# A change to a kernel

A Trainium2 kernel in raw Bass. Each change is traced through the code before it is run; then its result is given, and at the end why.

## The inputs

The reference program's inputs, by name, type and shape:

~~~text
x: float32 [16, 64, 256]
ctx_2048: float32 [16, 64, 256]
L0_xattn_wq: float32 [256, 256]
L0_xattn_bq: float32 [256]
L0_xattn_wkv: float32 [512, 256]
L0_xattn_bkv: float32 [512]
L0_xattn_wp: float32 [256, 256]
L0_xattn_bp: float32 [256]
L0_ffn_gate_weight: float32 [8, 256]
L0_ffn_gate_w: float32 [8, 176, 256]
L0_ffn_up_w: float32 [8, 176, 256]
L0_ffn_down_w: float32 [8, 256, 176]
L0_ffn_sh_gate_w: float32 [352, 256]
L0_ffn_sh_up_w: float32 [352, 256]
L0_ffn_sh_down_w: float32 [256, 352]
L1_xattn_Wq: float32 [256, 2048]
L1_xattn_Wk: float32 [256, 2048]
L1_xattn_Wv: float32 [256, 2048]
L1_xattn_Wo: float32 [2048, 256]
L1_ffn_W: float32 [256, 256]
L1_ffn_b: float32 [256]
L1_ffn_lora_A: float32 [8, 16, 256]
L1_ffn_lora_B: float32 [8, 256, 16]
L1_ffn_gate_w: float32 [8, 256]
L1_ffn_gate_b: float32 [8]
L2_xattn_Wh: float32 [2, 128, 128]
L2_xattn_wg_w: float32 [256, 256]
L2_xattn_wo_w: float32 [256, 256]
L2_xattn_gn_gamma: float32 [256]
L2_xattn_gn_beta: float32 [256]
L2_ffn_Wg: float32 [256, 8]
L2_ffn_W1: float32 [8, 256, 704]
L2_ffn_W3: float32 [8, 256, 704]
L2_ffn_W2: float32 [8, 704, 256]
L3_ffn_W_q: float32 [256, 128]
L3_ffn_keys: float32 [2, 64, 64]
L3_ffn_down_embed: float32 [512, 256]
L3_ffn_up_embed: float32 [512, 256]
L3_ffn_gate_w: float32 [256, 1024]
L3_ffn_up_w: float32 [256, 1024]
L3_ffn_down_w: float32 [1024, 256]
~~~

## The kernel

This version passes the check below. Parts that the changes do not touch are left out, as marked.

~~~python
import itertools
from contextlib import ExitStack, contextmanager
import concourse.bass as bass
import numpy as np
from concourse import mybir
F32 = mybir.dt.float32
I32 = mybir.dt.int32
U32 = mybir.dt.uint32
ALU = mybir.AluOpType
ACT = mybir.ActivationFunctionType
AX = mybir.AxisListType
P = 128
T = 1024
D = 256
KB = D // P
NT = T // P
# ... lines 17 to 23 left out
EXPERTS = 8
TILES = 2 * T // P + EXPERTS - 1
# ... lines 26 to 31 left out
        self.eng, self.sem, self.passed, self.base, self.n = eng, sem, passed, 0, 0
# ... lines 33 to 54 left out
class Core:
    def __init__(self, nc, ctx, dram):
        self.nc, self.ctx, self.dram = nc, ctx, dram
# ... lines 58 to 60 left out
    def sb(self, name, shape, dt=F32):
        return self.ctx.enter_context(self.nc.sbuf_tensor(name, shape, dt))
    def sem(self, name):
        return self.ctx.enter_context(self.nc.semaphore(name))
# ... lines 65 to 79 left out
    def take(self, *dims, dt=F32, rows=P):
        n = int(np.prod(dims))
        assert self.at + n <= self.width, (self.at, n, self.width)
        ap = self.buf[0:rows, self.at:self.at + n]
        self.at += n
        if dt != F32:
            ap = ap.bitcast(dt)
        if len(dims) > 1:
            names = "abcde"[:len(dims)]
            ap = ap.rearrange(f"p ({' '.join(names)}) -> p {' '.join(names)}",
                              **{c: d for c, d in zip(names[1:], dims[1:])})
        return ap
def bc(ap, axis, n):
    shape = list(ap.shape)
    return ap.unsqueeze(axis).broadcast_to(shape[:axis] + [n] + shape[axis:])
# ... lines 95 to 112 left out
    k.zeros = k.sb("zeros", [P, P])
    k.half = k.sb("half", [P, 1])
    k.strip8 = k.sb("strip8", [P, 4])
    k.strip1 = k.sb("strip1", [P, 4])
    k.col8 = k.sb("col8", [P, 4, 32])
    k.strips = k.sb("strips", [P, 2, 4, 4])
    k.strip_ok = k.sem("strip_ok")
    k.bank = k.ctx.enter_context(nc.psum_tensor("bank", [P, 8, 512], F32))
    k.big = k.sb("big", [P, 38200])
# ... lines 122 to 125 left out
    k.moe, k.moe_at = None, None
# ... lines 127 to 139 left out
def constants(k):
    def pool(e):
# ... lines 142 to 150 left out
        e.memset(k.zeros[:, :], 0.0).then_inc(k.const, 1)
# ... lines 152 to 190 left out
def ln_stats_dve(e, k, ch, t, p):
    ch.step_fixed(e.bn_stats(k.st[p][:, :], k.X[:, t, :]))
    ch.step(e.bn_aggr(k.mv[p][:, :], k.st[p][:, :]))
    e.tensor_scalar(k.ve[p][:, :], k.mv[p][:, 1:2], LN_EPS, None, ALU.add).then_inc(k.ln_var, 1)
# ... lines 195 to 211 left out
def ln_tiles_dve(e, k, ch, at0, free=None, then=None):
# ... lines 213 to 230 left out
        ins = e.transpose(k.bank[:, b, kb * P:(kb + 1) * P], k.xs[p][:, kb * P:(kb + 1) * P],
                          k.ident[:, :])
    ins.then_inc(k.xt_ps, 1)
def ln_copy_act(e, k, at, dst, b):
    e.wait_ge(k.xt_ps, at + 1 + CREDIT)
    e.copy(dst, k.bank[:, b, 0:D].rearrange("p (k m) -> p k m", k=KB)).then_inc(k.xt_sb, 1)
def qdq_dve(e, ch, src, dst, s3):
    am, s, rs = s3[:, 0:1], s3[:, 1:2], s3[:, 2:3]
    ch.step(e.tensor_reduce(am, src, AX.X, ALU.max, apply_absolute_value=True))
# ... lines 240 to 245 left out
def mm(e, out, pairs, start=True, stop=True):
    for n, (a, b) in enumerate(pairs):
        ins = e.matmul(out, a, b, start=start and n == 0, stop=stop and n == len(pairs) - 1)
    return ins
def attention_qdq(k, l):
    H, HD = 16, 16
    HP, RG, R = H // 2, 4, 32
    at0 = 8 * l
    done0 = LOADED + 8 * l
    A = Arena(k.arena_buf, 16200)
    W = Arena(k.early, 3472)
# ... lines 257 to 273 left out
    S = {n: k.sem("a0_" + n) for n in per_tile + ("wq_ld", "wk_ld", "wp_ld", "w_dq", "w_ps", "w_sb", "hd", "p_sb",
                                                 "pt_ps", "pt_sb")}
# ... lines 276 to 334 left out
    def dve(e):
        ch = k.chain(e, "dve")
# ... lines 337 to 343 left out
        def maxima(t):
            p = t % 2
            e.wait_ge(S["s_ps"], t + 1)
            s = k.bank[:, SC:SC + RG, 0:4 * SEQ].rearrange("p r (h m) -> p r h m", m=SEQ)
            m = mx[p].rearrange("p (r h) -> p r h", r=RG)
            ch.step(e.tensor_reduce(m, s, AX.X, ALU.max))
            e.tensor_tensor(pr[p], s, bc(m, 3, SEQ), ALU.subtract).then_inc(S["d_sb"], 1)
# ... lines 351 to 358 left out
        def result(t):
            e.wait_ge(S["y_ps"], t + 1)
# ... lines 361 to 371 left out
        e.tensor_tensor(bkm, bc(odd, 1, KB), bc(bqk[:, 2:4], 2, 2), ALU.mult).then_inc(S["hd"], 1)
# ... lines 373 to 390 left out
    def act(e):
        def weights(w, b):
            e.wait_ge(S["w_ps"], w + 1)
            e.copy(wT[w], k.bank[:, b, :].rearrange("p (k m) -> p k m", k=KB)).then_inc(S["w_sb"], 1)
# ... lines 395 to 414 left out
        def exps(t):
            e.wait_ge(S["d_sb"], t + 1)
            for r in (0, 2):
                e.activation(pr[t % 2][:, r:r + 2], pr[t % 2][:, r:r + 2], ACT.Exp, scale=float(HD) ** -0.5)\
                    .then_inc(S["p_sb"], 1)
# ... lines 420 to 424 left out
        def values(t):
            e.wait_ge(S["v_ps"], t + 1)
            e.wait_ge(k.masks, masks0 + 11)
            if t >= 2:
                e.wait_ge(S["o_ps"], t - 1)
            for c in (0, 1):
                ins = e.copy(vbd[t % 2][half(c), :, :, c, 0:HD],
                             k.bank[half(c), V, 0:D].rearrange("p (b h d) -> p b h d", b=2, d=HD))
            ins.then_inc(S["v_cp"], 1)
        def out_rows(t):
            e.wait_ge(S["ot_ps"], t + 1)
            e.copy(oT[t % 2], k.bank[:, TO, 0:D].rearrange("p (k m) -> p k m", k=KB)).then_inc(S["ot_sb"], 1)
# ... lines 437 to 456 left out
    def pe(e):
        bank = k.bank
# ... lines 459 to 485 left out
        def values(t):
            if t >= 3:
                e.wait_ge(k.x_tile, done0 + t - 2)
            if t >= 1:
                e.wait_ge(S["v_cp"], t)
            for b in (0, 1):
                for kb in range(KB):
                    for c in (0, 1):
                        ins = e.matmul(bank[half(c), V, b * P:(b + 1) * P],
                                       k.CTXT[:, kb, t * P + b * SEQ:t * P + (b + 1) * SEQ],
                                       wv[:, kb, c * P:(c + 1) * P], start=kb == 0, stop=kb == KB - 1)
            ins.then_inc(S["v_ps"], 1)
# ... lines 498 to 534 left out
        def result(t):
# ... lines 536 to 539 left out
            mm(e, bank[:, V, D:2 * D], [(oT[t % 2][:, kb], wT[1][:, kb]) for kb in range(KB)]).then_inc(S["y_ps"], 1)
# ... lines 541 to 585 left out
def experts(k, l, F, chunk, row, base, shared_expert, prefix):
    E = EXPERTS
# ... lines 588 to 601 left out
    A = Arena(k.big[:, low:3384], 3384 - low)
# ... lines 603 to 615 left out
    A = Arena(k.big[:, low:3384], 3384 - low)
# ... lines 617 to 619 left out
    if shared_expert:
        A = Arena(k.big[:, 3384:16200], 16200 - 3384)
# ... lines 622 to 624 left out
        FS, FB = 352, (128, 128, 96)
# ... lines 626 to 635 left out
    if k.moe_at is None:
        S = {n: k.sem("m_" + n) for n in MOE_SEMS}
        k.moe, k.moe_at = S, {n: 0 for n in MOE_SEMS}
    S, start = k.moe, dict(k.moe_at)
    ends = dict(gate_ld=16 * (1 + 4 * shared_expert), wts=16 * 2 * E, xn_st=16 * NT, lg_ps=NT, mx=1, ex=1, mk=1, cnt=1,
                hot=2, inv_ps=1, inv_sb=1, inv_t=1, inv=1, eid=1, xgt_ps=TILES, xgt_sb=TILES, gu_ps=TILES, hs=TILES, h_sb=TILES,
                ht_ps=TILES, ht_act=TILES, ht_dve=TILES * (NB > 4), y_ps=TILES, y_sb=TILES, ga0=16 * NT, ga1=16 * NT,
                sh_ps=6, sh_s=6, sh_u=6, sh_h=6, shy_ps=NT, shy=NT)
    ends.update({f"xg{q}": 16 * len(range(q, TILES, RING)) for q in range(RING)})
    ends.update({f"y_st{q}": 16 * len(range(q, TILES, YS)) for q in range(YS)})
    k.moe_at = {n: start[n] + ends[n] for n in MOE_SEMS}
# ... lines 647 to 652 left out
    def after(e, name, n):
        e.wait_ge(S[name], start[name] + n)
    def tell(ins, name, n=1):
# ... lines 656 to 676 left out
    def pool(e):
        for t in range(NT):
            ln_rstd_pool(e, k, at0 + t, t % 2)
        if shared_expert:
            for n in range(6):
                after(e, "sh_u", n + 1)
                both = sh[0:FB[n % 3], n // 3, n % 3]
                tell(e.tensor_tensor(both, both, sg[n % 2][0:FB[n % 3]], ALU.mult), "sh_h")
        after(e, "inv", 1)
        after(e, "xn_st", 16 * NT)
        for s in range(TILES):
            if s >= RING:
                after(e, "xgt_ps", s - RING + 1)
            tell(e.indirect_dma_start(xg[:, s % RING], None, xn_d, bass.IndirectOffsetOnAxis(ap=inv[:, s:s + 1], axis=0)),
# ... lines 691 to 693 left out
        for t in range(NT):
            if t >= 2:
                e.wait_ge(k.x_tile, done0 + t - 1)
            for q in (0, 1):
                tell(e.indirect_dma_start(ya[:, 2 * (t % 2) + q], None, yg_d,
                                          bass.IndirectOffsetOnAxis(ap=idx[:, q, t:t + 1], axis=0)), f"ga{t % 2}", 16)
    def dve(e):
        ch = k.chain(e, "dve")
        for t in (0, 1):
            ln_stats_dve(e, k, ch, t, t)
# ... lines 704 to 706 left out
        for t in range(NT):
# ... lines 708 to 711 left out
            if t + 2 < NT:
                ln_stats_dve(e, k, ch, t + 2, p)
# ... lines 714 to 716 left out
        tell(e.tensor_tensor(LG, lg, bc(mxr, 2, E), ALU.subtract), "mx")
        after(e, "ex", 1)
        ch.step(e.tensor_reduce(smr, EX, AX.X, ALU.add))
        ch.step(e.reciprocal(rir, smr))
        ch.step(e.tensor_tensor(EX, EX, bc(rir, 2, E), ALU.mult))
        if shared_expert:
            ch.step(e.tensor_reduce(GS, EX.rearrange("p t (g e) -> p t g e", g=4), AX.X, ALU.max))
            rank_dve(e, ch, k, GM, GS, 4, ra, rb)
            ch.step(e.tensor_tensor(EX.rearrange("p t (g e) -> p t g e", g=4),
                                    EX.rearrange("p t (g e) -> p t g e", g=4), bc(GM, 3, 2), ALU.mult))
# ... lines 727 to 729 left out
        if not shared_expert:
            ch.step(e.tensor_reduce(smr, W8, AX.X, ALU.add))
            ch.step(e.reciprocal(rir, smr))
            ch.step(e.tensor_tensor(W8, W8, bc(rir, 2, E), ALU.mult))
# ... lines 734 to 736 left out
        for n, d in enumerate((1, 2, 4)):
# ... lines 738 to 741 left out
        for n, d in enumerate((1, 2, 4)):
# ... lines 743 to 747 left out
        ch.step(e.tensor_tensor(PRE, PRE, bc(bx, 1, NT), ALU.add))
# ... lines 749 to 756 left out
        ch.step(e.tensor_tensor(slot, bc(pt, 3, TILES), bc(bc(k.slot_no[:, :], 1, NT), 1, 2), ALU.is_equal))
        ch.step(e.tensor_tensor(slot, slot, bc(bc(k.token_no[:, :], 2, TILES), 1, 2), ALU.mult))
        for q in (0, 1):
            tell(e.tensor_tensor(hot[:, q], bc(pr[:, q], 2, P), bc(k.row_no[:, :], 1, NT), ALU.is_equal), "hot")
        after(e, "inv_ps", 1)
        tell(e.tensor_copy(invT[0:TILES], k.bank[0:TILES, INV, 0:P]), "inv_sb")
        after(e, "inv_t", 1)
        tell(e.tensor_copy(inv, k.bank[:, INV, P:P + TILES]), "inv")
        for d, w in ((pos[:, 0], wA), (pos[:, 1], wB)):
            ch.step(e.tensor_tensor(CN, DM, bc(d, 2, E), ALU.is_equal))
            ch.step(e.tensor_tensor(CN, CN, W8, ALU.mult))
            ch.step(e.tensor_reduce(w, CN, AX.X, ALU.add))
        ch.step(e.tensor_tensor(eq, bc(bend, 1, TILES), bc(k.slot_no[:, :], 2, E), ALU.is_le))
# ... lines 770 to 793 left out
        def result(s):
            after(e, "y_ps", s + 1)
# ... lines 796 to 798 left out
        for s in range(TILES):
# ... lines 800 to 804 left out
        for s in range(TILES - 1 - LAG, TILES):
# ... lines 806 to 812 left out
    def act(e):
        for t in range(NT):
# ... lines 815 to 818 left out
            e.copy(dst, k.bank[:, TURN + t % 2, 0:D].rearrange("p (k m) -> p k m", k=KB)).then_inc(k.xt_sb, 1)
        def shared(n):
# ... lines 821 to 825 left out
            tell(e.copy(sh[0:m, n // 3, n % 3], k.bank[0:m, b + 1, :]), "sh_u")
        after(e, "mx", 1)
        tell(e.activation(EX, LG, ACT.Exp), "ex")
# ... lines 829 to 831 left out
        def rows(s):
# ... lines 833 to 835 left out
            tell(e.copy(xgT[s % 2], k.bank[:, XT[s % 2], 0:D].rearrange("p (k m) -> p k m", k=KB)), "xgt_sb")
# ... lines 837 to 843 left out
        def turned(s):
            after(e, "ht_ps", s + 1)
            if s >= 1 + LAG:
                after(e, "y_ps", s - LAG)
            n = min(NB, 4)
            tell(e.copy(hT[s % 2][0:row, 0:n], k.bank[0:row, HT[s % 2], 0:n * P].rearrange("p (b m) -> p b m", m=P)),
# ... lines 850 to 855 left out
        for s in range(TILES + LAG):
            if s < TILES:
                gate(s)
            if s + 1 < TILES and not LAG:
# ... lines 860 to 862 left out
            if s + 1 < TILES and LAG:
# ... lines 864 to 866 left out
        for s in range(TILES - 1, TILES):
            store(s)
    def pe(e):
        bank = k.bank
# ... lines 871 to 878 left out
        def shared_down(t):
# ... lines 880 to 885 left out
            tell(mm(e, bank[:, SHY[t % 2], 0:D],
                    [(sh[0:n, t // 4, b, t % 4 * P:(t % 4 + 1) * P], shd[0:n, b]) for b, n in enumerate(FB)]), "shy_ps")
# ... lines 888 to 914 left out
        for q in (0, 1):
            after(e, "hot", q + 1)
            for t in range(NT):
                ins = e.matmul(bank[0:TILES, INV, 0:P], slot[:, q, t], hot[:, q, t], start=q == 0 and t == 0,
# ... lines 919 to 921 left out
        tell(e.transpose(bank[:, INV, P:P + TILES], invT[0:TILES], k.ident[0:TILES, 0:TILES]), "inv_t")
# ... lines 923 to 942 left out
        def gate_up(s):
# ... lines 944 to 946 left out
            for c in range(2 * NC):
# ... lines 948 to 951 left out
                if c == 0 and s + 1 < TILES:
# ... lines 953 to 964 left out
        def down(s):
# ... lines 966 to 973 left out
            tell(ins, "y_ps")
        place(0)
        turn(0)
        for s in range(TILES + 1 + LAG):
            if s < TILES:
                gate_up(s)
            if LAG and 1 <= s <= TILES:
# ... lines 981 to 983 left out
            if s + 1 < TILES:
                turn(s + 1)
            if not LAG and s < TILES:
# ... lines 987 to 990 left out
def attention_wide(k, l):
    H, HD = 16, 128
# ... lines 993 to 995 left out
    A = Arena(k.arena_buf, 16200)
# ... lines 997 to 1006 left out
    A = Arena(k.big[:, 8000:16200], 8200)
    kT = [A.take(T) for _ in range(FIRST)]
    v = [A.take(NT, HD) for _ in range(FIRST)]
    S = {n: k.sem("a2_" + n) for n in
         ("w0", "w1", "w2", "w3", "o0", "o1", "f_ps", "f_sb", "s_ps", "d_sb", "p_sb", "pb", "qk_ps", "qk_sb", "v_ps", "v_sb", "pt_ps",
          "pt_act", "pt_dve", "wo_ps", "wo_sb", "c_ps", "c_sb")}
    wsem, osem = [S["w0"], S["w1"], S["w2"], S["w3"]], [S["o0"], S["o1"]]
    g = k.dram
    masks0 = k.count_masks(1)
    QK0, VB, TB, CB, SB_ = 0, 2, 2, 4, 6
# ... lines 1017 to 1042 left out
    def dve(e):
        ch = k.chain(e, "dve")
        e.sem_inc(S["wo_sb"], 2)
        for t in (0, 1):
            ln_stats_dve(e, k, ch, t, t)
        for t in range(NT):
            ln_norm_dve(e, k, at0 + t, t, t % 2).then_inc(k.ln_out, 1)
            if t + 2 < NT:
                ln_stats_dve(e, k, ch, t + 2, t % 2)
# ... lines 1052 to 1058 left out
        def softmax(h):
# ... lines 1060 to 1062 left out
            e.tensor_tensor(s_sb, s, bc(mx, 2, SEQ), ALU.subtract).then_inc(S["d_sb"], 1)
# ... lines 1064 to 1066 left out
            e.tensor_tensor(pb[0:64, :, 0], s_sb[0:64], bc(ri[0:64], 2, SEQ), ALU.mult)
            e.tensor_tensor(pb[64:128, :, 1], s_sb[64:128], bc(ri[64:128], 2, SEQ), ALU.mult).then_inc(S["pb"], 1)
# ... lines 1069 to 1073 left out
        def pT_copy(h):
            e.wait_ge(S["pt_ps"], h + 1)
            e.tensor_copy(pT[:, 4:8], k.bank[:, TB + 1, :].rearrange("p (t m) -> p t m", m=P))\
# ... lines 1077 to 1091 left out
    def act_first(e):
        for h in range(FIRST):
            e.wait_ge(S["f_ps"], 2 * h + 1)
            e.copy(v[h], k.bank[:, first_bank(2 * h):first_bank(2 * h) + 2, :].rearrange("p b (t d) -> p (b t) d", d=HD))\
                .then_inc(S["f_sb"], 1)
            e.wait_ge(S["f_ps"], 2 * h + 2)
            e.copy(kT[h], k.bank[:, first_bank(2 * h + 1):first_bank(2 * h + 1) + 2, :].rearrange("p b n -> p (b n)"))\
                .then_inc(S["f_sb"], 1)
    def act(e):
        for t in range(NT):
            ln_copy_act(e, k, at0 + t, k.XNT[:, :, t * P:(t + 1) * P], t % 2)
        def qk_copy(h):
            for n in range(2 if h < FIRST else 4):
# ... lines 1105 to 1107 left out
                else:
                    ins = e.copy(kT[h % FIRST][:, (n - 2) * HALF:(n - 1) * HALF], k.bank[:, QK0 + n % 2, :])
# ... lines 1110 to 1113 left out
        def rest(h):
            e.wait_ge(S["pt_ps"], h + 1)
            e.copy(pT[:, 0:4], k.bank[:, TB, :].rearrange("p (t m) -> p t m", m=P)).then_inc(S["pt_act"], 1)
            e.wait_ge(S["c_ps"], h + 1)
            e.copy(cT, k.bank[:, CB:CB + 2, :].rearrange("p b n -> p (b n)")).then_inc(S["c_sb"], 1)
# ... lines 1119 to 1127 left out
    def values(e, h, b):
        for t in range(NT):
            ins = mm(e, k.bank[:, b + t // 4, (t % 4) * HD:(t % 4 + 1) * HD],
                     [(k.CTXT[:, kb, t * P:(t + 1) * P], w3[h % FIRST][:, 2, kb]) for kb in range(KB)])
        return ins
    def pe_first(e):
        for h in range(FIRST):
            e.wait_ge(wsem[h], 16)
            for n in (2 * h, 2 * h + 1):
# ... lines 1137 to 1139 left out
                if n % 2 == 0:
                    ins = values(e, h, b)
# ... lines 1142 to 1146 left out
    def pe(e):
        bank = k.bank
# ... lines 1149 to 1152 left out
        def project(h):
# ... lines 1154 to 1160 left out
            if h >= FIRST:
                values(e, h, VB).then_inc(S["v_ps"], 1)
        def scores(h):
            e.wait_ge(S["qk_sb"], qk_at(h + 1) + 2)
            for t in range(NT):
                for b in (0, 1):
                    c = slice((2 * t + b) * SEQ, (2 * t + b + 1) * SEQ)
# ... lines 1168 to 1170 left out
        def turn_p(h):
            e.wait_ge(S["pb"], h + 1)
            for t in range(NT):
                ins = e.transpose(bank[:, TB + t // 4, (t % 4) * P:(t % 4 + 1) * P],
# ... lines 1175 to 1214 left out
        self.sem, self.names = sem, names
# ... lines 1216 to 1223 left out
def lora_mixture(k, l):
    E, R = EXPERTS, 16
    at0, done0 = 8 * l, LOADED + 8 * l
    A = Arena(k.arena_buf, 16200)
    W = Arena(k.late[:, 2100:4100], 2000)
    ga = W.take(KB, E + E * R)
# ... lines 1230 to 1233 left out
    ex = [A.take(1, E) for _ in (0, 1)]
# ... lines 1235 to 1237 left out
    xa = [A.take(E, R) for _ in (0, 1)]
    xaT = [A.take(P) for _ in (0, 1)]
    tmp = [A.take(D) for _ in (0, 1)]
    ld = k.sem("l3_ld")
# ... lines 1242 to 1244 left out
    g = k.dram
    def sp(e):
        for dst, src in ((ga, g["l3_ga"]), (wt, g["l3_w"]), (lb, g["l3_b"]),
                         (bias, g["l3_bias"].partition_broadcast(P)), (gb, g["l3_gb"].partition_broadcast(P))):
            e.dma_start(dst, src).then_inc(ld, 16)
# ... lines 1250 to 1253 left out
    def dve(e):
        ch = k.chain(e, "dve")
        e.wait_ge(ld, 16 * 5)
        def body(i, ahead):
            for p in (0, 1):
# ... lines 1259 to 1261 left out
                dve_.done(e.tensor_scalar(ex[p][:, 0], lg[p][:, 0], m1[p], None, ALU.subtract))
                rank_dve(e, ch, k, mk[p], lg[p], E, ra, rb)
            for p in (0, 1):
                act_.wait(e, i, p, "exp")
                ch.step(e.tensor_tensor(ex[p], ex[p], mk[p], ALU.mult))
                ch.step(e.tensor_reduce(m1[p], ex[p], AX.X, ALU.add))
                ch.step(e.reciprocal(m1[p], m1[p]))
                ch.step(e.tensor_scalar(ex[p][:, 0], ex[p][:, 0], m1[p], None, ALU.mult))
                dve_.done(e.tensor_tensor(xa[p], k.bank[:, 4 * p + 1, E:E + E * R].rearrange("p (e r) -> p e r", r=R),
                                          bc(ex[p][:, 0], 2, R), ALU.mult))
# ... lines 1272 to 1279 left out
    def act(e):
        for i in tiles(e):
            for p in (0, 1):
                ln_copy_act(e, k, i * 2 + (at0 + p), k.xT[p][:, :, :], 4 * p)
            for p in (0, 1):
                dve_.wait(e, i, p, "shift")
                act_.done(e.activation(ex[p], ex[p], ACT.Exp))
            for p in (0, 1):
                pe_.wait(e, i, p, "turn")
                act_.done(e.copy(xaT[p], k.bank[:, 4 * p + 3, 0:P]))
    def pe(e):
        bank = k.bank
        e.wait_ge(ld, 16 * 5)
        for i in tiles(e):
# ... lines 1294 to 1296 left out
            for p in (0, 1):
                e.wait_ge(k.xt_sb, i * 2 + (at0 + p + 1 + CREDIT))
                pe_.done(mm(e, bank[:, 4 * p + 1, 0:E + E * R], [(k.xT[p][:, kb], ga[:, kb]) for kb in range(KB)]))
# ... lines 1300 to 1307 left out
def retention(k, l):
    H, HD = 2, 128
    at0, done0 = 8 * l, LOADED + 8 * l
    A = Arena(k.arena_buf, 16200)
    W = Arena(k.late[:, 4100:6900], 2800)
# ... lines 1313 to 1324 left out
    ld = k.sem("r4_ld")
# ... lines 1326 to 1335 left out
    SB_ = 3
    g = k.dram
    def sp(e):
        for dst, src in ((wh, g["r4_wh"]), (wg, g["r4_wg"]), (wo, g["r4_wo"]), (dn, g["r4_decay"]),
                         (gam, g["r4_gamma"].partition_broadcast(P)), (bet, g["r4_beta"].partition_broadcast(P))):
            e.dma_start(dst, src).then_inc(ld, 16)
# ... lines 1342 to 1354 left out
    def dve(e):
        ch = k.chain(e, "dve")
        e.wait_ge(ld, 16 * 6)
        def body(i, ahead):
            for p in (0, 1):
                pe_.wait(e, i, p, "qk")
                dve_.done(e.tensor_copy(kd[p], bc(k.bank[:, 4 * p + 2, 0:2 * P]
# ... lines 1362 to 1397 left out
    def act(e):
        for i in tiles(e):
            for p in (0, 1):
                ln_copy_act(e, k, i * 2 + (at0 + p), k.xT[p][:, :, :], 4 * p)
            for p in (0, 1):
                pe_.wait(e, i, p, "qk")
                act_.done(e.copy(qs[p], k.bank[:, 4 * p + 1, 0:2 * P].rearrange("p (h m) -> p h m", h=H)))
        for i in tiles(e):
            for p in (0, 1):
                pe2.wait(e, i, p, "turn")
                act2.done(e.copy(yT[p], k.bank[:, 4 * p + 1, 0:D].rearrange("p (k m) -> p k m", k=KB)))
    def pe(e):
        bank = k.bank
        e.wait_ge(ld, 16 * 6)
        S = bank[:, SB_, 0:H * SEQ]
        e.matmul(S, k.zeros[:, 0:P], k.zeros[:, 0:H * SEQ], start=True, stop=False)
# ... lines 1414 to 1439 left out
        e.matmul(S, k.zeros[:, 0:P], k.zeros[:, 0:H * SEQ], start=False, stop=True).then_inc(one, 1)
# ... lines 1441 to 1460 left out
        for i in range(NT // 2 - 1):
            project(i)
            outs(i + 1)
        project(NT // 2 - 1)
    return dict(sp=sp, pool=pool, dve=dve, act=act, pe=pe)
def decay_masks(heads, n):
    gam = np.float32(1.0) - np.float32(2.0) ** (np.float32(-5.0) - np.arange(heads, dtype=np.float32))
    idx = np.arange(n, dtype=np.float32)
    expo = idx[None, :] - idx[:, None]
    d = np.where(expo[None] <= 0, gam[:, None, None].astype(np.float64) ** expo[None], 0.0)
    d = d / np.sqrt(d.sum(axis=-1))[:, None, :]
    return d.astype(np.float32).transpose(2, 0, 1)
def feature_attention(k, l):
    G = 8
    J = 4
    R = 32
    RG = P // R
# ... lines 1478 to 1484 stand in the diff
    A_, B_ = 0, 1
# ... lines 1486 to 1493 stand in the diff
    nT = [A.take(D) for _ in (0, 1)]
    cv = [A.take(KB, GT, R) for _ in (0, 1)]
    pt = [B.take(RG, 2, D) for _ in (0, 1)]
    vs, od = A.take(2 * D), A.take(2 * D)
# ... lines 1498 to 1503 stand in the diff
        return u // UNITS, u % UNITS // 2, u % 2
    def strips(pair):
# ... lines 1506 to 1524 stand in the diff
            if t >= 2:
                after(e, "v_ps", UNITS * (t - 1))
            for kb in range(KB):
                src = k.CTXT[:, kb, t * P:(t + 1) * P].rearrange("p (h j c) -> p h j c", j=2, c=G)
                for j in (0, 1):
                    ins = e.tensor_copy(places(t % 2)[:, kb * G:(kb + 1) * G, j, 2 * G * j:2 * G * j + G], src[:, :, j])
# ... lines 1531 to 1537 stand in the diff
        ln_rstd_pool(e, k, at0 + 1, 1)
        for p in (0, 1):
# ... lines 1540 to 1554 stand in the diff
            if t >= 2:
                after(e, "s_ps", STEPS * UNITS * (t - 1))
                after(e, "xm", t - 1)
            ln_norm_dve(e, k, at0 + t, t, t % 2).then_inc(k.ln_out, 1)
        def top(u, r):
            t, b, jp = halves(u)
            step = STEPS * u + r
# ... lines 1562 to 1568 stand in the diff
            after(e, "od", t + 1)
            ch.step(e.reciprocal(rec, od[:, D:2 * D]))
            e.tensor_tensor(tmp, od[:, 0:D], rec, ALU.mult).then_inc(S["v_sb"], 1)
        def final(t):
            after(e, "v_sb", t + 1)
            e.tensor_tensor(k.X[:, t, :], k.X[:, t, :], tmp, ALU.add).then_inc(k.x_tile, 1)
        e.wait_ge(k.masks, masks0 + 2)
        for t in (0, 1):
            ln_stats_dve(e, k, ch, t, t)
            norm(t)
        for u in range(AHEAD):
            for r in range(RG):
                top(u, r)
        for u in range(NU):
            t = u // UNITS
# ... lines 1584 to 1596 stand in the diff
        final(NT - 1)
    def act(e):
# ... lines 1599 to 1609 stand in the diff
                r = slice(strips(pair)[0], strips(pair)[1] + 1)
                e.activation(pt[u % 2][:, r].rearrange("p r j n -> p r (j n)"), k.bank[:, r, :], ACT.Exp,
                             scale=float(G) ** -0.5).then_inc(S["ex"], 1)
        def sums(t):
            after(e, "v_ps", UNITS * (t + 1))
            if t > 0:
                after(e, "o_ps", t)
            e.copy(vs, k.bank[:, VB, :]).then_inc(S["vs"], 1)
        def sorted_out(t):
            after(e, "o_ps", t + 1)
            if t > 0:
# ... lines 1621 to 1635 stand in the diff
        bank = k.bank
        def scores(u, r):
            t, b, jp = halves(u)
            step = STEPS * u + r
            if u % UNITS == 0 and r == 0:
                e.wait_ge(k.ln_out, at0 + t + 1)
                after(e, "cm", t + 1)
            if step >= SBN:
                after(e, "mx", step - SBN + 1)
            q = slice(r * R, (r + 1) * R)
            e.matmul(bank[:, SBK + step % SBN, :], k.xs[t % 2][q, b * P:(b + 1) * P],
                     cm[t % 2][q, 2 * jp:2 * jp + 2].rearrange("p j n -> p (j n)"), start=True, stop=True)\
                .then_inc(S["s_ps"], 1)
# ... lines 1649 to 1676 stand in the diff
        def values(u, j):
            t, nb, jp = halves(u)
            if j == 0:
                after(e, "ex", 2 * u + 2)
                if u % UNITS == 0:
                    after(e, "cv", t + 1)
                    if t > 0:
                        after(e, "vs", t)
            for r in range(RG):
                ins = e.matmul(bank[r * R:(r + 1) * R, VB, jp * D:(jp + 1) * D], cv[t % 2][:, nb, r * J + 2 * jp + j],
                               pt[u % 2][:, r, j], start=nb == 0 and jp == 0 and j == 0,
                               stop=nb == 1 and j == 1, skip_group_check=True)
# ... lines 1689 to 1694 stand in the diff
                for jp in (0, 1):
                    ins = e.matmul(bank[:, OB, part * D:(part + 1) * D], sel[:, 2 * part + jp],
# ... lines 1697 to 1703 stand in the diff
            if u == UNITS - 1:
                turn_maxima(0)
        for u in range(NU):
            t = u // UNITS
            more = u + AHEAD < NU
            if more:
                scores(u + AHEAD, 0)
# ... lines 1711 to 1724 stand in the diff
            if u > 0:
                values(u - 1, 1)
        values(NU - 1, 0)
        values(NU - 1, 1)
        sort(NT - 1)
    return dict(sp=sp, pool=pool, dve=dve, act=act, pe=pe)
def peer_mlp(k, l):
    I = 1024
    K, TOP, NE = PEER_KEYS, PEER_TOP, PEER_EXPERTS
    RD, HALF = 64, T // 2
    IB, EB, UB = I // P, NE // P, 4
    MINE, SETS = 4, (0, 2, 6)
    at0, done0 = 8 * l, LOADED + 8 * l
    A, A2 = Arena(k.arena_buf, 16200), Arena(k.late, 8800)
    W = Arena(k.early, 13200)
    wq = W.take(KB, P)
    keys = W.take(2, K)
# ... lines 1742 to 1751 left out
    m0, m1, m8, ex = [W.take(NT, TOP) for _ in range(4)]
# ... lines 1753 to 1759 left out
    names = ("ld", "xd", "xp", "q_ps", "q_sb", "k_ps", "r_sb", "g_ps", "silu", "h", "e_ps", "e_sb", "top", "exp",
             "ix", "near", "oh", "sum", "w", "wt_ps", "he", "o_ps", "st")
    S = {n: k.sem("p7_" + n) for n in names}
    g = k.dram
# ... lines 1764 to 1767 left out
    def sp(e):
        e.wait_ge(k.x_tile, LOADED + 8 * min(l, 6))
        for dst, src in ((wq, g["p7_q"]), (keys, g["p7_keys"]), (wgu, g["p7_gu"]), (de, g["p7_de"]),
                         (ue, g["p7_ue"]), (dn, g["p7_dn"])):
            e.dma_start(dst, src).then_inc(S["ld"], 16)
# ... lines 1773 to 1795 left out
    def dve(e):
        ch = k.chain(e, "dve")
        for t in (0, 1):
            ln_stats_dve(e, k, ch, t, t)
        for t in range(NT):
            p = t % 2
            ln_norm_dve(e, k, at0 + t, t, p).then_inc(k.ln_out, 1)
            if t + 2 < NT:
                ln_stats_dve(e, k, ch, t + 2, p)
# ... lines 1805 to 1816 left out
        def both(b):
            r = slice(UB * b, UB * b + UB)
            ch.step(e.tensor_tensor(alls, bc(m0[:, r], 3, TOP), bc(m1[:, r], 2, TOP), ALU.add))
# ... lines 1820 to 1824 left out
            e.tensor_tensor(ex[:, r], m8[:, r], bc(m8[:, r, 0], 2, TOP), ALU.subtract).then_inc(S["top"], 1)
# ... lines 1826 to 1828 left out
        def places(b):
            r = slice(UB * b, UB * b + UB)
# ... lines 1831 to 1834 left out
            for at, f in ((fa, f0), (fb, f1)):
                ch.step(e.tensor_tensor(pick, bc(at[:, r], 3, TOP), bc(bc(eight, 1, TOP), 1, UB), ALU.is_equal))
                ch.step(e.tensor_tensor(pick, pick, bc(f[:, r], 2, TOP), ALU.mult))
# ... lines 1838 to 1842 left out
            ch.step(e.tensor_reduce(sm[:, r], ex[:, r], AX.X, ALU.add))
            ch.step(e.reciprocal(ri[:, r], sm[:, r]))
            e.tensor_tensor(w8[:, r], ex[:, r], bc(ri[:, r], 2, TOP), ALU.mult).then_inc(S["ix"], 1)
# ... lines 1846 to 1858 left out
        def weighted(u):
            e.wait_ge(S["wt_ps"], u + 1)
            e.wait_ge(S["e_sb"], EB * (u // UB + 1))
            c = slice(u % UB * P, (u % UB + 1) * P)
# ... lines 1863 to 1872 left out
        for b in (0, 1):
            sides(b)
            product(3 * b + 1)
            both(b)
# ... lines 1877 to 1918 left out
    def act(e):
        def turned(t):
# ... lines 1921 to 1923 left out
            e.copy(dst, k.bank[:, TURN + t % 2, 0:D].rearrange("p (k x h) -> p k h x", k=KB, h=2)).then_inc(k.xt_sb, 1)
# ... lines 1925 to 1932 left out
        def exp(b):
            r = slice(UB * b, UB * b + UB)
            e.wait_ge(S["top"], b + 1)
            e.activation(ex[:, r], ex[:, r], ACT.Exp).then_inc(S["exp"], 1)
        def hot(n, pair):
            for m in range(n, n + pair):
# ... lines 1939 to 1946 left out
            for m in range(n, n + pair):
                u, c = m // MINE, m % MINE
                e.wait_ge(S["near"], m + 1)
                e.activation(OB[u % 2][:, c], away[m % 2], ACT.Relu, bias=w8[:, u, c:c + 1], scale=-2.0)\
# ... lines 1951 to 1956 left out
        for n in (0, 1):
            e.wait_ge(S["q_ps"], n + 1)
            e.copy(qT[:, HALF * n:HALF * n + HALF].rearrange("p (j x h) -> p j h x", j=2, h=2),
                   k.bank[:, QB + n, :].rearrange("p (j h x) -> p j h x", j=2, h=2)).then_inc(S["q_sb"], 1)
        for h in (0, 1):
            e.wait_ge(S["k_ps"], h + 1)
            e.copy(rs[:, h], k.bank[:, QB + h, :].rearrange("p (u c) -> p u c", c=2 * K)).then_inc(S["r_sb"], 1)
# ... lines 1964 to 1991 left out
    def pe(e):
        bank = k.bank
# ... lines 1994 to 2030 left out
        def down(u):
# ... lines 2032 to 2035 left out
            c = slice(u % UB * P, (u % UB + 1) * P)
            for b in range(IB):
                e.matmul(bank[:, OUT + u % 2, 0:D], hT[:, u // UB, b, c], dn[:, b], start=b == 0, stop=False)
        def down_e(u):
            e.wait_ge(S["he"], u + 1)
            c = slice(u % UB * P, (u % UB + 1) * P)
# ... lines 2042 to 2046 left out
        e.wait_ge(S["ld"], 16 * 6)
# ... lines 2048 to 2056 left out
        for h in (0, 1):
            r = slice(RD * h, RD * h + RD)
# ... lines 2059 to 2091 left out
def later_layers(a, rows, cols):
    def packed(w):
        return w.reshape(w.shape[0], -1, P, w.shape[2]).transpose(0, 2, 1, 3)
# ... lines 2095 to 2098 left out
    g["m1_gu"] = packed(np.concatenate([a["L0_ffn_gate_w"], a["L0_ffn_up_w"]], axis=1).transpose(0, 2, 1))
    g["m1_d"] = a["L0_ffn_down_w"].transpose(0, 2, 1)
    g["m5_gate"] = rows(a["L2_ffn_Wg"])
    g["m5_gu"] = packed(np.concatenate([a["L2_ffn_W1"], a["L2_ffn_W3"]], axis=2))
    g["m5_d"] = np.pad(a["L2_ffn_W2"], ((0, 0), (0, 64), (0, 0)))
    heads = [a["L1_xattn_" + n].reshape(KB, P, 16, P).transpose(2, 1, 0, 3) for n in ("Wq", "Wk", "Wv")]
    g["a2_qkv"] = np.stack(heads, axis=2)
    g["a2_o"] = a["L1_xattn_Wo"].reshape(16, P, D)
    lora_a = a["L1_ffn_lora_A"].reshape(-1, D)
    g["l3_ga"] = rows(np.concatenate([a["L1_ffn_gate_w"], lora_a], axis=0).T)
    g["l3_w"] = rows(a["L1_ffn_W"].T)
    g["l3_b"] = a["L1_ffn_lora_B"].transpose(0, 2, 1).reshape(-1, D)
    g["l3_bias"], g["l3_gb"] = a["L1_ffn_b"], a["L1_ffn_gate_b"]
    g["r4_wh"] = a["L2_xattn_Wh"].transpose(1, 0, 2)
    g["r4_wg"], g["r4_wo"] = rows(a["L2_xattn_wg_w"]), rows(a["L2_xattn_wo_w"])
    g["r4_gamma"], g["r4_beta"] = a["L2_xattn_gn_gamma"], a["L2_xattn_gn_beta"]
    g["r4_decay"] = np.tile(decay_masks(2, SEQ), (2, 1, 1))
    g["p7_q"] = rows(a["L3_ffn_W_q"])
    g["p7_keys"] = np.tile(a["L3_ffn_keys"].transpose(1, 0, 2), (2, 1, 1))
    gu = np.stack([a["L3_ffn_gate_w"].reshape(D, 2, 512), a["L3_ffn_up_w"].reshape(D, 2, 512)], axis=2)
    g["p7_gu"] = gu.reshape(KB, P, 4, 512).transpose(1, 0, 2, 3)
    g["p7_de"], g["p7_ue"], g["p7_dn"] = rows(a["L3_ffn_down_embed"].T), rows(a["L3_ffn_up_embed"]), rows(a["L3_ffn_down_w"])
# ... lines 2121 to 2130 stand in the diff
        dram = dict(dram, xn=nc.dram_tensor("xn", (T, D), F32, kind="Internal").ap(),
                    yg=nc.dram_tensor("yg", (TILES * P, D), F32, kind="Internal").ap(),
                    xd=nc.dram_tensor("xd", (T, D), F32, kind="Internal").ap(), out=out)
        k = shared(nc, ctx, dram)
        stages = [constants(k)] + [MAKERS[l](k, n) for n, l in enumerate(which)]
        out_st = k.sem("out_st")
        block = ctx.enter_context(nc.Block())
        def run(e, who):
            for n, s in enumerate(stages):
                if who + "_first" in s:
                    s[who + "_first"](e)
                if n > 1 and who != "sp":
                    e.wait_ge(k.x_tile, LOADED + 8 * (n - 1))
                if who in s:
                    s[who](e)
        @block.sync
        def _(e):
            xr = dram["x"].rearrange("(t p) d -> p t d", p=P)
# ... lines 2149 to 2168 left out
def laid_out(a):
    def rows(w):
        return w.reshape(-1, P, w.shape[1]).transpose(1, 0, 2)
    def cols(v):
        return v.reshape(-1, P).T
    ctx = a["ctx_2048"].reshape(T, D)
    g = dict(x=a["x"].reshape(T, D), ctx=ctx, ctxT=rows(ctx.T))
    g["wq"], g["wp"] = rows(a["L0_xattn_wq"]), rows(a["L0_xattn_wp"])
    g["wkT"], g["wvT"] = rows(a["L0_xattn_wkv"][:D].T), rows(a["L0_xattn_wkv"][D:].T)
    g["bqk"] = np.concatenate([cols(a["L0_xattn_bq"]), cols(a["L0_xattn_bkv"][:D])], axis=1)
    spread = np.zeros((2, SEQ, 8, 2, 16), np.float32)
    for c in (0, 1):
        spread[c, :, :, c] = a["L0_xattn_bkv"][D:].reshape(8, 2, 16)[:, c]
    by_half = np.arange(D).reshape(8, 2, 16).transpose(1, 0, 2).reshape(D)
    g["wvT"], g["bv"], g["bp"] = g["wvT"][:, :, by_half], spread.reshape(P, 8, 2, 16), a["L0_xattn_bp"]
    g.update(later_layers(a, rows, cols))
    return g
def kernel(**inputs):
    import concourse.bacc as bacc
    from concourse.bass_utils import run_bass_kernel_spmd
    a = {n: np.asarray(v) for n, v in inputs.items()}
    nc = bacc.Bacc("TRN2", target_bir_lowering=False, num_devices=1)
    arrays, dram = {}, {}
    for name, v in laid_out(a).items():
        arrays[name] = np.ascontiguousarray(v)
        dram[name] = nc.dram_tensor(name, v.shape, mybir.dt.from_np(v.dtype), kind="ExternalInput").ap()
    out = nc.dram_tensor("out", (T, D), F32, kind="ExternalOutput").ap()
    program(nc, dram, out)
    r = run_bass_kernel_spmd(nc, [arrays], core_ids=[0])
    return r.results[0]["out"].reshape(a["x"].shape)
~~~

## The check

Each version is built for the chip and then run in the instruction-level simulator with its race detector on. The run must end, and the outputs must be finite and agree with the reference within bounds. A version can fail by a data race, a semaphore race, a deadlock, NaN or inf, wrong values, a read of memory that it has not written, or a refusal by the build. The simulator fills memory that was never written with NaN and refuses most reads of bytes that still belong to an earlier tile.

## Change 1, to the kernel above

~~~diff
--- before.py
+++ after.py
@@ -1478,7 +1478,7 @@
     GT = P // G
     UNITS = 4
     NU = UNITS * NT
-    AHEAD = UNITS + 1
+    AHEAD = UNITS + 2
     STEPS = 4
     TB, SBK, SBN, VB = 0, 4, 3, 7
     NTB, OB = TB + 2, TB + 3
@@ -1486,8 +1486,8 @@
     at0, done0 = 8 * l, LOADED + 8 * l
     masks0 = k.count_masks(10)
     A, B = Arena(k.big[:, 3384:16200], 16200 - 3384), Arena(k.late, 8800)
-    cr, tables = A.take(NT, D), A.take(8, P)
-    sel, ind = tables[:, 0:4], tables[:, 4:8]
+    cr, sel = A.take(NT, 2, D), A.take(4, P)
+    tm = [A.take(J, D) for _ in (0, 1)]
     xm = [B.take(J, D) for _ in (0, 1)]
     cm = [B.take(J, D) for _ in (0, 1)]
     nm = [A.take(2, P) for _ in (0, 1)]
@@ -1498,6 +1498,8 @@
     rec, tmp = A.take(D), A.take(D)
     names = ("ld", "cm", "xm", "cv", "s_ps", "mx", "nt_ps", "nm", "t_ps", "ex", "v_ps", "vs", "o_ps", "od", "v_sb")
     S, start = k.again(names)
+    for n in ("tm", "less", "sel"):
+        S[n], start[n] = k.sem("f6_" + n), 0
     def after(e, name, n):
         e.wait_ge(S[name], start[name] + n)
     def halves(u):
@@ -1506,19 +1508,27 @@
         return (0, 1) if pair == A_ else (2, 3)
     def sp(e):
         e.wait_ge(k.moe["y_ps"], k.moe_at["y_ps"] - TILES + NT)
-        e.dma_start(cr, k.dram["ctx"].rearrange("(t p) d -> p t d", p=P)).then_inc(S["ld"], 16)
-        e.dma_start(tables, k.dram["f6_tables"]).then_inc(S["ld"], 16)
+        e.dma_start(cr, k.dram["f6_keys"]).then_inc(S["ld"], 16)
+        e.wait_ge(k.moe["y_ps"], k.moe_at["y_ps"] - TILES + 2 * NT)
+        e.dma_start(sel, k.dram["f6_tables"]).then_inc(S["sel"], 16)
     def pool(e):
         def keys(t):
             if t >= 2:
                 after(e, "s_ps", STEPS * UNITS * (t - 1))
-            e.tensor_tensor(cm[t % 2], bc(cr[:, t], 1, J), bc(k.strip8[:, :], 2, D), ALU.mult).then_inc(S["cm"], 1)
+            e.tensor_tensor(cm[t % 2].rearrange("p (v j) d -> p v j d", j=2), bc(cr[:, t], 2, 2),
+                            bc(k.strip8[:, :].rearrange("p (v j) -> p v j", j=2), 3, D), ALU.mult).then_inc(S["cm"], 1)
         def queries(t):
             e.wait_ge(k.ln_out, at0 + t + 1)
             if t >= 2:
                 after(e, "t_ps", 2 * UNITS * (t - 1))
             e.tensor_tensor(xm[t % 2], bc(k.xs[t % 2][:, :], 1, J), bc(k.strip8[:, :], 2, D), ALU.mult)\
                 .then_inc(S["xm"], 1)
+        def less(t):
+            after(e, "xm", t + 1)
+            for jp in (0, 1):
+                after(e, "tm", 2 * t + jp + 1)
+                both = xm[t % 2][:, 2 * jp:2 * jp + 2]
+                e.tensor_tensor(both, both, tm[t % 2][:, 2 * jp:2 * jp + 2], ALU.add).then_inc(S["less"], 1)
         def places(p):
             return cv[p].rearrange("p k (h j) c -> p (k h) j c", j=2)
         def values(t):
@@ -1531,7 +1541,7 @@
             ins.then_inc(S["cv"], 1)
         for p in (0, 1):
             e.memset(nm[p], 0.0).then_inc(k.masks, 1)
-        after(e, "ld", 32)
+        after(e, "ld", 16)
         keys(0)
         ln_rstd_pool(e, k, at0, 0)
         queries(0)
@@ -1540,15 +1550,18 @@
             for j in (0, 1):
                 e.memset(places(p)[:, :, j, 2 * G * (1 - j):2 * G * (2 - j)], 0.0).then_inc(k.masks, 1)
                 e.memset(places(p)[:, :, j, 2 * G * j + G:2 * G * j + 2 * G], 1.0).then_inc(k.masks, 1)
-        values(0)
         keys(1)
         queries(1)
+        less(0)
+        values(0)
         values(1)
         for t in range(2, NT):
             keys(t)
             ln_rstd_pool(e, k, at0 + t, t % 2)
+            less(t - 1)
             queries(t)
             values(t)
+        less(NT - 1)
     def dve(e):
         ch = k.chain(e, "dve")
         def norm(t):
@@ -1562,7 +1575,8 @@
             if t >= 2 and u % UNITS == 0 and r == 0:
                 after(e, "nt_ps", t - 1)
             after(e, "s_ps", step + 1)
-            e.tensor_reduce(nm[t % 2][:, b, r * R + 2 * jp:r * R + 2 * jp + 2],
+            c = r * R + 2 * G * (1 - jp)
+            e.tensor_reduce(nm[t % 2][:, b, c:c + 2 * G:G],
                             k.bank[:, SBK + step % SBN, :].rearrange("p (j n) -> p j n", j=2), AX.X, ALU.max,
                             negate=True).then_inc(S["mx"], 1)
         def quotient(t):
@@ -1584,13 +1598,12 @@
             if u + AHEAD < NU:
                 for r in range(RG):
                     top(u + AHEAD, r)
+            if u % UNITS == 0 and t + 2 < NT:
+                ln_stats_dve(e, k, ch, t + 2, t % 2)
             if u % UNITS == 1 and t + 2 < NT:
-                ln_stats_dve(e, k, ch, t + 2, t % 2)
-            if u % UNITS == 2:
-                if t + 2 < NT:
-                    norm(t + 2)
-                if t > 0:
-                    quotient(t - 1)
+                norm(t + 2)
+            if u % UNITS == 2 and t > 0:
+                quotient(t - 1)
             if u % UNITS == 3 and t > 0:
                 final(t - 1)
         quotient(NT - 1)
@@ -1599,11 +1612,19 @@
         e.sem_inc(k.xt_sb, NT)
         def maxima(t):
             after(e, "nt_ps", t + 1)
+            if t > 0:
+                after(e, "tm", 2 * t)
+            e.copy(nT[t % 2], k.bank[:, NTB, 0:D]).then_inc(S["nm"], 1)
+        def placed(t, jp):
+            after(e, "nm", t + 1)
             if t >= 2:
-                after(e, "t_ps", 2 * UNITS * (t - 1))
-            e.copy(nT[t % 2], k.bank[:, NTB, 0:D]).then_inc(S["nm"], 1)
-        def exps(u):
-            for n, pair in enumerate((B_, A_)):
+                after(e, "less", 2 * (t - 2) + jp + 1)
+            for j in (2 * jp, 2 * jp + 1):
+                ins = e.activation(tm[t % 2][:, j], nT[t % 2], ACT.Identity,
+                                   scale=k.strip8[:, (j + 2) % J:(j + 2) % J + 1])
+            ins.then_inc(S["tm"], 1)
+        def exps(u, pairs):
+            for n, pair in pairs:
                 after(e, "t_ps", 2 * u + n + 1)
                 if u >= 2 and n == 0:
                     after(e, "v_ps", u - 1)
@@ -1621,15 +1642,23 @@
                 after(e, "v_sb", t)
             e.copy(od, k.bank[:, OB, :]).then_inc(S["od"], 1)
         maxima(0)
+        placed(0, 0)
+        placed(0, 1)
         for u in range(NU):
             t = u // UNITS
-            exps(u)
+            more = t + 1 < NT
+            exps(u, ((0, B_),))
+            if u % UNITS == 2 and more:
+                maxima(t + 1)
+            exps(u, ((1, A_),))
+            if u % UNITS == 2 and more:
+                placed(t + 1, 0)
+            if u % UNITS == 3 and more:
+                placed(t + 1, 1)
             if u % UNITS == 0 and t > 0:
                 sums(t - 1)
             if u % UNITS == 1 and t > 0:
                 sorted_out(t - 1)
-            if u % UNITS == UNITS - 1 and t + 1 < NT:
-                maxima(t + 1)
         sums(NT - 1)
         sorted_out(NT - 1)
     def pe(e):
@@ -1649,28 +1678,24 @@
         def turned(u, pair):
             t, nb, jp = halves(u)
             if u % UNITS == 0 and pair == B_:
-                after(e, "xm", t + 1)
-                after(e, "nm", t + 1)
+                after(e, "less", 2 * t + 1)
+            if u % UNITS == 1 and pair == B_:
+                after(e, "less", 2 * t + 2)
+            if u % UNITS == 3 and pair == B_ and t + 1 < NT:
+                after(e, "nm", t + 2)
             if u % UNITS == 2 and t > 0 and pair == B_:
                 after(e, "od", t)
             if u > 0:
                 after(e, "ex", 2 * u - (1 if pair == B_ else 0))
             for r in strips(pair):
                 q = slice(r * R, (r + 1) * R)
-                e.matmul(bank[:, TB + r, :], cr[q, t, nb * P:(nb + 1) * P],
-                         xm[t % 2][q, 2 * jp:2 * jp + 2].rearrange("p j n -> p (j n)"), start=True, stop=True)
-        def less(u, pair):
-            t, nb, jp = halves(u)
-            for j in (0, 1):
-                for r in strips(pair):
-                    q = slice(r * R, r * R + J)
-                    ins = e.matmul(bank[:, TB + r, j * D:(j + 1) * D], ind[q, 2 * jp + j], nT[t % 2][q, :],
-                                   start=False, stop=True, skip_group_check=True)
+                ins = e.matmul(bank[:, TB + r, :], cr[q, t, jp, nb * P:(nb + 1) * P],
+                               xm[t % 2][q, 2 * jp:2 * jp + 2].rearrange("p j n -> p (j n)"), start=True, stop=True)
             ins.then_inc(S["t_ps"], 1)
         def turn_maxima(t):
             after(e, "mx", STEPS * UNITS * (t + 1))
             if t > 0:
-                after(e, "ex", 2 * UNITS * t - 1)
+                after(e, "ex", 2 * UNITS * t - 3)
             for b in (0, 1):
                 ins = e.transpose(bank[:, NTB, b * P:(b + 1) * P], nm[t % 2][:, b, :], k.ident[:, :])
             ins.then_inc(S["nt_ps"], 1)
@@ -1689,6 +1714,8 @@
             if j == 1:
                 ins.then_inc(S["v_ps"], 1)
         def sort(t):
+            if t == 0:
+                after(e, "sel", 16)
             after(e, "vs", t + 1)
             after(e, "ex", 2 * UNITS * (t + 1) + (3 if t + 1 < NT else 0))
             for part in (0, 1):
@@ -1697,7 +1724,7 @@
                                    vs[:, jp * D:(jp + 1) * D], start=jp == 0, stop=jp == 1, skip_group_check=True)
             ins.then_inc(S["o_ps"], 1)
         e.sem_inc(k.xt_ps, NT)
-        after(e, "ld", 32)
+        after(e, "ld", 16)
         for u in range(AHEAD):
             for r in range(RG):
                 scores(u, r)
@@ -1711,14 +1738,12 @@
                 scores(u + AHEAD, 1)
             turned(u, B_)
             turned(u, A_)
-            less(u, B_)
-            less(u, A_)
             if more:
                 scores(u + AHEAD, 2)
                 scores(u + AHEAD, 3)
             if u > 0:
                 values(u - 1, 0)
-            if u % UNITS == UNITS - 1 and t + 1 < NT:
+            if u % UNITS == 2 and t + 1 < NT:
                 turn_maxima(t + 1)
             if u % UNITS == 1 and t > 0:
                 sort(t - 1)
@@ -2121,10 +2146,11 @@
     sel = np.zeros((2, 2, 4, 2, 2, 8, 4, 2, 2, 8), np.float32)
     for part, jp, r, j, c in itertools.product(range(2), range(2), range(4), range(2), range(8)):
         sel[part, jp, r, j, part, c, r, jp, j, c] = 1.0
-    ind = np.tile(np.eye(4, dtype=np.float32), (8, 1)).reshape(8, 4, 4)
-    ind = np.concatenate([ind[0:1], np.zeros((7, 4, 4), np.float32)]).reshape(32, 4)
-    ind = np.repeat(np.tile(ind, (4, 1))[:, :, None], P, axis=2)
-    g["f6_tables"] = np.concatenate([sel.reshape(4, P, P).transpose(1, 0, 2), ind], axis=1)
+    g["f6_tables"] = sel.reshape(4, P, P).transpose(1, 0, 2)
+    ctx = np.repeat(a["ctx_2048"].reshape(NT, 4, 4, 8, 1, D), 2, axis=4)
+    for v in (0, 1):
+        ctx[:, :, 2 - 2 * v:4 - 2 * v, 0, v] = 1.0
+    g["f6_keys"] = ctx.reshape(NT, P, 2, D).transpose(1, 0, 2, 3)
     return g
 def program(nc, dram, out, which=range(LAYERS)):
     with ExitStack() as ctx:
~~~

### Trace

1. The hunks in order.
- AHEAD 5→6.
- Arena A: `cr` becomes [P,8,2,256], `sel` [P,4,128], `tm` is two of [P,4,256]; `ind` goes.
- New semaphores tm, less, sel, each starting at 0.
- SP: `cr` from f6_keys (ld 16); `sel` after a later y_ps count.
- Pool: `keys` takes a v axis; new `less(t)` adds tm into xm; ld wait 16; `values(0)` moves.
- DVE: nm columns change; stats and norm come one unit earlier.
- ACT: new `placed`, split `exps`, earlier `maxima`.
- PE: `less` matmuls go, t_ps moves into `turned`, turn_maxima moves to u%4==2.
- Host: f6_tables shrinks, f6_keys is new.

2. Space. Columns: cr 4096, sel 512, tm 2048, nm 512, nT 512, cv 2048, vs+od 1024, rec+tmp 512: 11264 of 12816. The visible takes fit, with 1552 columns left.

3. Does the early `cr` load overwrite live layer-5 weights? `cr` covers big columns 3384–7479, `sel` 7480–7991. The host arrays (W2 padded by 64 rows) and the range 38200-3384 = 34816 = 8×4352 suggest 4352 columns per expert, so expert 0 would end at 7736 and expert 1 at 12088. The placement lines are left out. An expert owns at most 1024/128 = 8 tiles, so y_ps at NT frees expert 0 and 2*NT frees expert 1. The two waits fit `cr` inside expert 0 and `sel` across the boundary. Nothing printed contradicts this. tm and the other buffers are written by engines that wait `k.x_tile, LOADED + 8 * (n - 1)`, after layer 5.

4. Are the key values right? The reshape is (NT,4,4,8,1,D), repeated on axis 4, so p = 32r+8g+c. For v=0, row c=0 of groups 2 and 3 becomes 1; for v=1, groups 0 and 1. `np.repeat` copies, so the input is not altered. Transposed, the array is [128,8,2,256], the shape of `cr`. In `keys`, cm[2v+jj] takes cr[v] times strip8 column 2v+jj, which keeps a group (by the strips' evident meaning) that holds real rows. cm is as before. All three operands are [P,2,2,D] in SBUF, legal for Pool.

5. Does the maximum land on the ones? For m=2jp+j the reduce writes column `r*R + 2*G*(1-jp)` plus 8j. With jp=0 that is group 2+j, with jp=1 group j: both are (m+2)%4, row 0. The largest slice is 112:128, two elements, inside nm. The transpose puts these on partitions; other nm columns were zeroed by the full memset, so other nT rows are zero. `placed` scales nT for m by strip8[(m+2)%4], leaving only the negated maximum of m on group (m+2)%4. cr[jp] has 1 there, so one matmul gives score minus maximum. xm and tm have disjoint supports, so the add loses nothing. The answer agrees.

6. Operands and first writers. The activation reads nT in SBUF with a [P,1] scale; the Trainium skill's page on ScalarE activation LUTs says scale may be a per-partition pointer and that cheap functions, identity among them, are in every set. strip8 was written by DVE; ACT is behind keys→cm→PE→s_ps→DVE→mx→PE→nt_ps. tm is written by `placed` before `less` waits tm ≥ 2t+jp+1. In `less`, `after(e, "xm", t + 1)` also covers Pool's own earlier write. sel is waited for by `sort(0)`; later sorts follow on PE.

7. Buffer reuse. `maxima(t)` overwrites nT[t%2] after tm ≥ 2t, so placed(t-1) is finished. `placed(t,jp)` for t=2, jp=0 waits less ≥ 1: tm[0][:,0:2] has been read. `queries(2)` overwrites xm[0] after t_ps 8, all of tile 0's turned matmuls. turned(u) waits less 2t+1 for jp=0 and 2t+2 at u%4==1 for jp=1. Units 2 and 3 reuse those halves. Each half is complete before its first read.

8. Bank 2 (NTB) is in pair B, strips (2,3). For t=1, turn_maxima runs at PE u=2 and needs ex ≥ 5; unit 2's B exponent makes ex 2·2+1 = 5, so ACT has left bank 2. The next write is turned(3,B), which waits nm ≥ 2, the copy's completion. For t=0, turned(0,B) waits less 1, which follows tm 1 and nm 1. In bank 3, sort(t-1) at u=4t+1 needs ex 8t+3, exactly B of that unit, and turned at 4t+2 waits od t. No bank conflict appears.

9. t_ps counts. `turned` ends with one increment per pair: B makes 2u+1, A makes 2u+2, the counts `exps` waits for. The skill's TensorE page says matmuls complete in program order, so incrementing the last of the two is enough. The two strips are different row tiles writing different banks.

10. First trips, deadlock. Pool does keys(0), queries(0), keys(1), queries(1), then blocks in less(0) on tm 1. PE's prologue needs cm 2 and ln_out 2 for scores(4) and (5), and both precede that block. turn_maxima(0) after u=3 needs mx 16 from DVE, then nt_ps 1, maxima(0), placed(0,·): less(0) proceeds. values(0) follows, before PE's first values need cv 1.

11. Does moving maxima make ACT and PE wait on each other? At ACT u=2: B exponent, maxima(1) (nt_ps 2), then A. PE at u=2 before turn_maxima needs scores(8), values(1,0) with ex 4, mx 32 and ex 5. None needs A of unit 2. mx 32 covers scores 4–7; unit 7 is issued at PE u=1 because AHEAD is 6. scores(8) needs norm(2), at DVE u=1 after top(7), and rstd(2), which Pool runs before less(1). Thus placed(1,·), less(1) and turned(4) follow.

12. Middle trip, t=3. PE u=14 issues scores(20), tile 5. norm(5) is at DVE u=13, with stats at u=12. Pool must reach rstd(5): its preceding iteration needs less(3) (ACT u=10 and 11), queries(4) with t_ps 24 (PE u=11), and values(4) with v_ps 12 (PE u=12). All come earlier. DVE's quotient(2) at u=14 follows top(20) and waits od 3 from ACT u=13. No cycle.

13. Last trip. PE u=26 runs turn_maxima(7), needing mx 128 = all 32 units; scores(31) was at u=25. At u=30 every turn_maxima, maxima and placed is guarded off. Pool's trailing less(7) serves PE u=28 and 29; tm 15 and 16 come from ACT u=26 and 27. It closes.

14. Early norm(t+2): it overwrites xs[t%2] after s_ps 16(t+1) and xm t+1, so scores and queries of tile t are done. Stats write the same small buffers as before, in DVE order before norm. top of tile 2 writes nm[0] after nt_ps 1.

15. Weighing. No fault was found. The riskiest new access is the SP load over layer 5's weights, whose layout is not printed; the 2*NT wait before `sel` is the line that closes it. Second is the new use of bank 2, closed by ex -3 and `after(e, "nm", t + 2)`. Forecast: a pass, with unseen semaphore capacity and layer-5 layout as residual risks.

Verdict before the run: it passes the check (chance of passing: 85 in 100).

### Result

The version passed the check. It also gave the right result on a Trainium2 chip.

## Why change 1 passed

A near version failed with a data race:

~~~text
RaceCondition: Single-core race (core 0)
READ(big) without proper synchronization with prior op WRITE(big) which is Pool instruction #286, but this READ is only synchronized with Pool instructions through #285.
Prior Instruction I-897 :  PL TensorTensor wait:S[a0_v_sb]>=56 out=[dt.float32@big_set+30424:[[38200, 128], [1, 1024]]] in=[dt.float32@xs1_set:[[256, 128], [0, 4], [1, 256]], dt.float32@strip8_set:[[4, 128], [1, 4], [0, 256]]] op=AluOpType.mult  update:S[a0_ot_sb]++1
[cut]
~~~

From that version to this one:

~~~diff
--- before.py
+++ after.py
@@ -1525,4 +1525,5 @@
                 .then_inc(S["xm"], 1)
         def less(t):
+            after(e, "xm", t + 1)
             for jp in (0, 1):
                 after(e, "tm", 2 * t + jp + 1)
~~~

The place that could most easily have broken is inside Pool. `queries(t)` writes `xm[t % 2]`, and the new `less(t)` reads it back through `both` on the same engine. The line that keeps it right is `after(e, "xm", t + 1)` at the head of `less`.

The near version lacks only that line. Its message names the earlier write as a Pool `TensorTensor` multiplying `xs1_set` by `strip8_set` into 1024 columns of `big`. That is `queries` for an odd tile, and its `a0_ot_sb++1` is therefore the increment of `xm` under a reused semaphore. The cut message does not print the reader; likely it is the add in `less`, which had synchronized with Pool only through #285.

The remaining wait, `after(e, "tm", 2 * t + jp + 1)`, speaks for ACT's `tm`. Its chain runs through scores, maxima and `nT`, none of which reads `xm`, so it reaches the write of `xm` only where it passes a later Pool increment, as `scores` of tile t + 1 does with the `cm` of `keys(t + 1)`; the last tile has no such increment.

The rule, from the message and the one-line repair, is that issue order on Pool did not count as synchronization. The Trainium skill's GPSIMD page says likewise that consecutive Pool instructions are no barrier between Q7 cores. Both operands here start at partition 0, so each core reads its own partitions; what the chip would do without the wait is not run.

The trace in hindsight. The forecast was right. Step 6 decided it: `after(e, "xm", t + 1)` "also covers Pool's own earlier write", which is the line the near version lacks. Step 15 nevertheless ranked the SP load over layer 5's weights as riskiest, and did not return to this wait.

The recounted numbers hold: 11264 columns taken, ex 5, mx 128, t_ps 24, tm 15 and 16.

Step 3's 4352 columns per expert was a guess, since the placement lines are left out, and step 6's writer of strip8 is also left out. The pass settles, for the simulated run, that the load raced with nothing and that semaphores sufficed; it does not confirm the 4352. The separate chip run gave the right result.

To carry over. When a change adds a Pool instruction in raw Bass that reads what an earlier Pool instruction wrote, look for a wait or an explicit drain that covers that write, such as a wait on its own semaphore; a wait on another engine's operand need not cover it.
